# A change to a kernel

A Trainium2 kernel in raw Bass. Each change is traced through the code before it is run; then its result is given, and at the end why.

## The inputs

The reference program's inputs, by name, type and shape:

~~~text
L0_attn_x: float32 [4, 2048, 512]
L0_attn_wq: float32 [512, 512]
L0_attn_wk: float32 [512, 512]
L0_attn_wv: float32 [512, 512]
L0_attn_wo: float32 [512, 512]
L0_ffn_W_r: float32 [512, 512]
L0_ffn_W_k: float32 [512, 512]
L0_ffn_W_v: float32 [512, 512]
L0_ffn_mu_r: float32 [512]
L0_ffn_mu_k: float32 [512]
~~~

## The kernel

This version passes the check below. Parts that the changes do not touch are left out, as marked.

~~~python
from contextlib import ExitStack
import numpy as np
import concourse.bass as bass
from concourse import mybir
F32 = mybir.dt.float32
F32R = mybir.dt.float32r
ALU = mybir.AluOpType
ACT = mybir.ActivationFunctionType
AX_X = mybir.AxisListType.X
P = 128
C = 512
KB = C // P
H = 16
D = C // H
HG = P // D
G = H // HG
UNROLL = 4
T = 512
J = T // P
WK, WQ, WV, WO, FK, FR, FV = range(7)
LN_EPS = 1e-5
DEN_EPS = 1e-6
class BlockNorm:
    def __init__(self, ctx, nc, sem):
        def sb(name, shape):
            return ctx.enter_context(nc.sbuf_tensor(name, shape, F32))
        self.nc = nc
        self.constants = sb("constants_sb", [P, 3, P])
        self.eye, self.upto, self.after = (self.constants[:, i, :] for i in range(3))
        self.power, self.epsilon, self.three_halves = sb("power", [P, J]), sb("epsilon", [P, J]), sb("three_halves", [P, J])
        self.x1 = [sb(f"x1_sb{i}", [P, J, C]) for i in range(2)]
        self.stats, self.mean_var = sb("f_stats", [P, J, 6]), sb("f_mean_var", [P, J, 2])
        self.rstd, self.xn = sb("f_rstd", [P, 4, J]), sb("f_xn", [P, J, C])
        self.x1_loaded = [sem(f"x1_loaded{i}") for i in range(2)]
        self.stats_done, self.meanvar_ready = sem("f_stats_done"), sem("f_meanvar_ready")
        self.rstd_step, self.rstd_ready, self.xn_ready = sem("f_rstd_step"), sem("f_rstd_ready"), sem("f_xn_ready")
    def statistics(self, dve, slot, loads):
        dve.wait_ge(self.x1_loaded[slot], loads)
        for j in range(J):
            last = self.nc.vector.bn_stats(self.stats[:, j, :], self.x1[slot][:, j, :])
        last.then_inc(self.stats_done, 1)
    def mean_and_variance(self):
        for j in range(J):
            last = self.nc.vector.bn_aggr(self.mean_var[:, j, :], self.stats[:, j, :])
        last.then_inc(self.meanvar_ready, 1)
    def normalize(self, dve, slot, count, tiles=range(J)):
        dve.wait_ge(self.rstd_ready, count)
        for j in tiles:
            last = self.nc.vector.tensor_scalar(self.xn[:, j, :], self.x1[slot][:, j, :], self.mean_var[:, j, 0:1],
                                                self.rstd[:, 3, j:j + 1], ALU.subtract, ALU.mult)
        if J - 1 in tiles:
            last.then_inc(self.xn_ready, 1)
    def inverse_deviation(self, pool, count):
        pool.wait_ge(self.meanvar_ready, count)
        inverse_square_root(self.nc, pool, self.mean_var[:, :, 1], [self.rstd[:, i, :] for i in range(4)],
                            self.power[:], self.epsilon[:], self.three_halves[:], self.rstd_step, self.rstd_ready, count)
def inverse_square_root(nc, pool, variance, columns, power, epsilon, three_halves, step, done, count):
    var, y, t, result = columns
    nc.gpsimd.tensor_tensor(var, variance, epsilon, ALU.add).then_inc(step, 1)
    pool.wait_ge(step, 6 * count - 5)
    nc.gpsimd.tensor_tensor(y, var, power, ALU.pow).then_inc(step, 1)
    pool.wait_ge(step, 6 * count - 4)
    nc.gpsimd.tensor_tensor(t, y, y, ALU.mult).then_inc(step, 1)
    pool.wait_ge(step, 6 * count - 3)
    nc.gpsimd.tensor_tensor(t, t, var, ALU.mult).then_inc(step, 1)
    pool.wait_ge(step, 6 * count - 2)
    nc.gpsimd.tensor_tensor(t, t, power, ALU.mult).then_inc(step, 1)
# ... lines 68 to 71 left out
class SplitWeights:
    def __init__(self, ctx, nc, sem, matrices):
        self.nc, self.matrices, self.raw = nc, matrices, {}
        self.hi = [ctx.enter_context(nc.sbuf_tensor(f"w_hi{i}", [P, KB, C], F32R)) for i in range(4)]
        self.lo = [ctx.enter_context(nc.sbuf_tensor(f"w_lo{i}", [P, KB, C], F32R)) for i in range(4)]
        self.loaded = [[sem(f"w_loaded{i}{j}") for j in range(2)] for i in range(4)]
        self.hi_ready, self.lo_ready = sem("w_hi_ready"), sem("w_lo_ready")
    def load(self, sp, i):
        for k in range(KB):
            sp.dma_start(self.raw[i][k], self.matrices[i][k * P:(k + 1) * P, :]).then_inc(self.loaded[i % 4][k // 2], 16)
    def high(self, act, i, k):
        act.wait_ge(self.loaded[i % 4][k // 2], 32 * (i // 4 + 1))
        self.nc.scalar.copy(self.hi[i % 4][:, k, :], self.raw[i][k]).then_inc(self.hi_ready, 1)
    def low(self, engine, operations, i, k):
        engine.wait_ge(self.hi_ready, i * KB + k + 1)
        operations.tensor_tensor(self.lo[i % 4][:, k, :], self.raw[i][k], self.hi[i % 4][:, k, :].bitcast(F32),
                                 ALU.subtract).then_inc(self.lo_ready, 1)
class KeyMix:
    def __init__(self, ctx, nc, sem):
        def sb(name, shape, dt=F32):
            return ctx.enter_context(nc.sbuf_tensor(name, shape, dt))
# ... lines 93 to 98 left out
        self.mu_loaded, self.rest_ready, self.carried = sem("mu_loaded"), sem("rest_ready"), sem("carried")
# ... lines 100 to 102 left out
    def gather(self, act, psum, k, count):
        act.wait_ge(self.xT_in_psum[k], count)
        act.wait_ge(self.carried, count)
        self.nc.scalar.copy(self.xT[:, k, 1:T + 1], psum[:]).then_inc(self.xT_ready[k], 1)
    def part_of_previous(self, act, m, k, count):
        act.wait_ge(self.xT_ready[k], count)
        self.nc.scalar.activation(self.part[m][k % 2][:], self.xT[:, k, 0:T], ACT.Copy,
                                  scale=self.rest[:, m, k:k + 1]).then_inc(self.part_ready[m], 1)
    def high(self, act, m, k, count):
        act.wait_ge(self.mixed_ready[m], count * KB - (KB - 1 - k))
        self.nc.scalar.copy(self.m_hi[m][:, k, :], self.mixed[m][k % 2][:]).then_inc(self.m_hi_ready[m], 1)
    def mix(self, dve, m, k, count):
        dve.wait_ge(self.part_ready[m], count * KB - (KB - 1 - k))
        if k >= 2:
            dve.wait_ge(self.m_ready[m][k - 2], count)
        self.nc.vector.scalar_tensor_tensor(self.mixed[m][k % 2][:], self.xT[:, k, 1:T + 1], self.mu[:, m, k:k + 1],
                                            self.part[m][k % 2][:], ALU.mult, ALU.add).then_inc(self.mixed_ready[m], 1)
    def low(self, dve, m, k, count):
        dve.wait_ge(self.m_hi_ready[m], count * KB - (KB - 1 - k))
        self.nc.vector.tensor_tensor(self.m_lo[m][:, k, :], self.mixed[m][k % 2][:], self.m_hi[m][:, k, :].bitcast(F32),
                                     ALU.subtract).then_inc(self.m_ready[m][k], 1)
def within(tile, ahead, tiles):
    return not isinstance(tile, int) or tile + ahead < tiles
def attention_phase(nc, sem, norm, weights, mixer, x, mu, tables, consts, x1_dram):
    B, L, _ = x.shape
    tiles = B * L // P
    per_batch = L // P
# ... lines 130 to 133 left out
    eye = norm.eye
    with ExitStack() as ctx:
        def sb(name, shape, dt=F32):
            return ctx.enter_context(nc.sbuf_tensor(name, shape, dt))
        def bank(name):
            return ctx.enter_context(nc.psum_tensor(name, [P, 512], F32))
        w_hi, w_lo = weights.hi, weights.lo
        table_sb = sb("table_sb", [P, per_batch + 1, 2 * D])
        tri_r = sb("tri_r", [P, 2 * P], F32R)
        zeros_r = sb("zeros_r", [P, C], F32R)
        x_sb = [sb(f"x_sb{u}", [P, C]) for u in range(UNROLL)]
        stats = [sb(f"stats{u}", [P, 6]) for u in range(2)]
        mean_var = [sb(f"mean_var{u}", [P, 2]) for u in range(2)]
        rstd = [sb(f"rstd{u}", [P, 4]) for u in range(2)]
        xn = sb("xn", [P, C])
        xnT_hi = [sb(f"xnT_hi{u}", [P, KB, P], F32R) for u in range(2)]
        xnT_lo = [sb(f"xnT_lo{u}", [P, KB, P], F32R) for u in range(2)]
        k_cos, k_sin, k_sum = sb("k_cos", [P, C]), sb("k_sin", [P, C]), sb("k_sum", [P, C])
        q_cos, q_sin, q_sum = sb("q_cos", [P, C]), sb("q_sin", [P, C]), sb("q_sum", [P, C])
        k_nat = [sb(f"k_nat{u}", [P, C]) for u in range(2)]
        k_hi, k_lo = sb("k_hi", [P, C], F32R), sb("k_lo", [P, C], F32R)
        q_nat, q_norm, v_nat = sb("q_nat", [P, C]), sb("q_norm", [P, C]), sb("v_nat", [P, C])
        prod = sb("prod", [P, C])
        den = sb("den", [P, 3, H])
        kT_pair = [sb(f"kT_pair{i}", [P, G, P], F32R) for i in range(2)]
        qT = sb("qT", [P, G, P])
        qx_hi = [sb(f"qx_hi{i}", [P, G, 2, P], F32R) for i in range(2)]
        qx_lo = [sb(f"qx_lo{i}", [P, G, 2, P], F32R) for i in range(2)]
# ... lines 162 to 165 left out
        bank4, bank5, kcum, kv = bank("bank4"), bank("bank5"), bank("kcum"), bank("kv")
        xnT_ps, outT_ps = bank2, bank0
        attn_ps = bank1
        kT_ps, qT_ps = bank2, bank5
        k_ps, v_ps, q_ps = bank3, bank3, bank4
        score_ps = [bank0, bank1, bank2, bank5]
        consts_loaded, table_loaded, tables_loaded = sem("consts_loaded"), sem("table_loaded"), sem("tables_loaded")
        tri_ready, consts_set, zeros_set = sem("tri_ready"), sem("consts_set"), sem("zeros_set")
        x_loaded = [sem(f"x_loaded{u}") for u in range(UNROLL)]
        x1_stored = [sem(f"x1_stored{u}") for u in range(UNROLL)]
        stats_done, meanvar_ready, rstd_ready = sem("stats_done"), sem("meanvar_ready"), sem("rstd_ready")
        rstd_step = sem("rstd_step")
        xn_ready = sem("xn_ready")
        xnT_in_psum, xnT_hi_ready, xnT_ready = sem("xnT_in_psum"), sem("xnT_hi_ready"), sem("xnT_ready")
        k_in_psum, q_in_psum, v_in_psum = sem("k_in_psum"), sem("q_in_psum"), sem("v_in_psum")
        k_rotated, q_rotated = sem("k_rotated"), sem("q_rotated")
        k_summed, q_summed = sem("k_summed"), sem("q_summed")
        k_ready, k_hi_ready, k_split, k_split_used = sem("k_ready"), sem("k_hi_ready"), sem("k_split"), sem("k_split_used")
        q_ready, v_ready = sem("q_ready"), sem("v_ready")
        kcum_ready, kcum_used = sem("kcum_ready"), sem("kcum_used")
        den_step, q_normed = sem("den_step"), sem("q_normed")
        kT_in_psum, kT_ready = sem("kT_in_psum"), sem("kT_ready")
        kT_hi_ready = [sem(f"kT_hi_ready{i}") for i in range(2)]
        qT_in_psum, qx_ready, qT_ready = sem("qT_in_psum"), sem("qx_ready"), sem("qT_ready")
        qx_doubled = [sem(f"qx_doubled{i}") for i in range(2)]
        qx_hi_ready = sem("qx_hi_ready")
        kv_ready, state_ready = sem("kv_ready"), sem("state_ready")
# ... lines 193 to 198 left out
        def heads(ap):
            return ap.rearrange("p (h d) -> p h d", d=D)
# ... lines 201 to 207 left out
        def split3(psum, lhs_hi, lhs_lo, rhs_hi, rhs_lo, start, stop):
            nc.tensor.matmul(psum, lhs_hi, rhs_hi, start=start, stop=False)
            nc.tensor.matmul(psum, lhs_lo, rhs_hi, start=False, stop=False)
            return nc.tensor.matmul(psum, lhs_hi, rhs_lo, start=False, stop=stop)
        @block.sync
        def _(sp):
            sp.dma_start(x_sb[0][:], x_tiles[0, :, :]).then_inc(x_loaded[0], 16)
            sp.dma_start(norm.constants[:, :, :], consts).then_inc(consts_loaded, 16)
            weights.load(sp, WK)
            sp.dma_start(x_sb[1][:], x_tiles[1, :, :]).then_inc(x_loaded[1], 16)
            weights.load(sp, WQ)
            sp.dma_start(table_sb[:, 0:1, :], tables[:, 0:1, :]).then_inc(table_loaded, 16)
            weights.load(sp, WV)
            sp.dma_start(table_sb[:, 1:, :], tables[:, 1:, :]).then_inc(tables_loaded, 16)
            sp.dma_start(x_sb[2][:], x_tiles[2, :, :]).then_inc(x_loaded[2], 16)
            weights.load(sp, WO)
            sp.dma_start(x_sb[3][:], x_tiles[3, :, :]).then_inc(x_loaded[3], 16)
            sp.dma_start(mixer.mu[:, :, :], mu).then_inc(mixer.mu_loaded, 16)
            def store(tile, turn, u):
                sp.wait_ge(x1_ready, tile + 2)
                sp.dma_start(x1_tiles[bass.ds(tile, 1), :, :].rearrange("o p c -> (o p) c"),
                             x_sb[u][:]).then_inc(x1_stored[u], 16)
                sp.wait_ge(x1_stored[u], 16 * turn + 16)
            def turns(first, last):
                with sp.Fori(first, last) as turn:
                    for u in range(UNROLL):
                        tile = turn * UNROLL + u
                        store(tile, turn, u)
                        sp.dma_start(x_sb[u][:], x_tiles[bass.ds(tile + UNROLL, 1), :, :].rearrange("o p c -> (o p) c")).then_inc(x_loaded[u], 16)
            turns(0, inner)
            sp.wait_ge(weights.lo_ready, 4 * KB)
            sp.dma_start(norm.x1[0][:, :, :], x1_blocks[0, :, :, :]).then_inc(norm.x1_loaded[0], 16)
            turns(inner, tiles // UNROLL - 1)
            for u in range(UNROLL):
                if u == UNROLL - 2:
                    sp.wait_ge(k_in_psum, tiles)
                    weights.load(sp, FK)
                store(tiles - UNROLL + u, tiles // UNROLL - 1, u)
                if u == UNROLL - 2:
                    for done in (q_in_psum, k_ready, q_ready, xnT_in_psum, k_rotated, q_rotated):
                        sp.wait_ge(done, tiles)
                    weights.load(sp, FR)
                    sp.wait_ge(weights.lo_ready, 5 * KB)
                    sp.dma_start(norm.x1[1][:, :, :], x1_blocks[1, :, :, :]).then_inc(norm.x1_loaded[1], 16)
                    sp.wait_ge(v_in_psum, tiles)
                    sp.wait_ge(mixer.xT_in_psum[KB - 1], 1)
                    weights.load(sp, FV)
        @block.tensor
        def _(pe):
            def transpose_xn():
                for k in range(KB):
                    last = nc.tensor.transpose(xnT_ps[:, k * P:(k + 1) * P], xn[:, k * P:(k + 1) * P], eye)
                last.then_inc(xnT_in_psum, 1)
            def project(psum, slot, w, blocks=range(KB)):
                for k in blocks:
                    last = split3(psum[:], xnT_hi[slot][:, k, :], xnT_lo[slot][:, k, :],
                                  w_hi[w][:, k, :], w_lo[w][:, k, :], k == 0, k == KB - 1)
                return last
            def keep_clock_up(products):
                for _ in range(products):
                    nc.tensor.matmul(kv[:], zeros_r[:, 0:P], zeros_r[:], start=True, stop=True, skip_group_check=True)
            def transpose_block(features, tile):
                for k in features:
                    if k == 0:
                        pe.wait_ge(norm.xn_ready, 1)
                        pe.wait_ge(v_ready, tile + 1)
                    elif k == 1:
                        pe.wait_ge(q_rotated, tile + 1)
                    else:
                        pe.wait_ge(mixer.xT_ready[k - 2], 1)
                    for j in range(J):
                        last = nc.tensor.transpose(xT_ps[k % 2][:, j * P:(j + 1) * P], norm.xn[:, j, k * P:(k + 1) * P], eye)
                    last.then_inc(mixer.xT_in_psum[k], 1)
            def step(tile, u):
                ahead, here = (u + 1) % 2, u % 2
                pe.wait_ge(k_ready, tile + 1)
                if within(tile, 1, tiles):
                    pe.wait_ge(xnT_ready, tile + 2)
                for g in range(G):
                    last = nc.tensor.transpose(kT_ps[:, g * P:(g + 1) * P], k_nat[here][:, g * P:(g + 1) * P], eye)
                last.then_inc(kT_in_psum, 1)
                pe.wait_ge(k_split, tile + 1)
                nc.tensor.matmul(kcum[:], tri_r[:, 0:P], k_hi[:], start=False, stop=False, skip_group_check=True)
                nc.tensor.matmul(kcum[:], tri_r[:, 0:P], k_lo[:], start=False, stop=True,
                                 skip_group_check=True).then_inc(kcum_ready, 1)
                if within(tile, 1, tiles):
                    pe.wait_ge(v_ready, tile + 1)
                    project(k_ps, ahead, WK).then_inc(k_in_psum, 1)
                    pe.wait_ge(kcum_used, tile + 1)
                    nc.tensor.matmul(kcum[:], tri_r[:, P:2 * P], k_hi[:], start=False, stop=False, skip_group_check=True)
                    nc.tensor.matmul(kcum[:], tri_r[:, P:2 * P], k_lo[:], start=False, stop=True,
                                     skip_group_check=True).then_inc(k_split_used, 1)
                else:
                    transpose_block(range(0, 2), tile)
                    pe.wait_ge(state_ready, tile + 1)
                    keep_clock_up(8)
                pe.wait_ge(q_normed, tile + 1)
                pe.wait_ge(scores_free[3], tile + 1)
# ... lines 306 to 362 left out
                last.then_inc(attn_ready, 1)
            pe.wait_ge(consts_set, 1)
            keep_clock_up(11)
            pe.wait_ge(consts_loaded, 16)
# ... lines 367 to 369 left out
            def first_project(psum, w):
                for k in range(KB):
                    pe.wait_ge(weights.lo_ready, w * KB + k + 1)
                    last = split3(psum[:], xnT_hi[0][:, k, :], xnT_lo[0][:, k, :],
                                  w_hi[w][:, k, :], w_lo[w][:, k, :], k == 0, k == KB - 1)
                return last
            first_project(k_ps, WK).then_inc(k_in_psum, 1)
            first_project(q_ps, WQ).then_inc(q_in_psum, 1)
            pe.wait_ge(xn_ready, 2)
            transpose_xn()
            pe.wait_ge(k_rotated, 1)
            first_project(v_ps, WV).then_inc(v_in_psum, 1)
            pe.wait_ge(tri_ready, 1)
            def empty_sums():
                nc.tensor.matmul(kcum[:], zeros_r[:, 0:P], zeros_r[:], start=True, stop=True, skip_group_check=True)
                nc.tensor.matmul(kv[:], zeros_r[:, 0:P], zeros_r[:], start=True, stop=True,
                                 skip_group_check=True).then_inc(kv_ready, 1)
            with pe.Fori(0, B - 1) as b:
                empty_sums()
                with pe.Fori(0, inner) as turn:
                    for u in range(UNROLL):
                        step(b * per_batch + turn * UNROLL + u, u)
            empty_sums()
            with pe.Fori(0, inner - 1) as turn:
                for u in range(UNROLL):
                    step((B - 1) * per_batch + turn * UNROLL + u, u)
            for u in range(UNROLL):
                step(tiles - UNROLL + u, u)
            keep_clock_up(16)
        @block.scalar
        def _(act):
            def xnT_high(slot, count):
                act.wait_ge(xnT_in_psum, count)
                nc.scalar.copy(xnT_hi[slot][:, :, :].rearrange("p k n -> p (k n)"), xnT_ps[:]).then_inc(xnT_hi_ready, 1)
            def keys(slot, count):
                act.wait_ge(k_summed, count)
                nc.scalar.activation(k_nat[slot][:], k_sum[:], ACT.Relu).then_inc(k_ready, 1)
                act.wait_ge(k_ready, count)
                nc.scalar.copy(k_hi[:], k_nat[slot][:]).then_inc(k_hi_ready, 1)
            def queries(count):
                act.wait_ge(q_summed, count)
                nc.scalar.activation(q_nat[:], q_sum[:], ACT.Relu).then_inc(q_ready, 1)
            def values(count):
                act.wait_ge(v_in_psum, count)
                nc.scalar.copy(v_nat[:], v_ps[:]).then_inc(v_ready, 1)
            def step(b, tile, u):
                last_tile = not within(tile, 1, tiles)
                act.wait_ge(kT_in_psum, tile + 1)
                for i in range(2):
                    nc.scalar.copy(kT_pair[i][half[i], :, :].rearrange("p g n -> p (g n)"),
                                   kT_ps[half[i], :]).then_inc(kT_hi_ready[i], 1)
                act.wait_ge(kv_ready, tile + b + 1)
                for q in range(HG):
                    own = slice(q * D, (q + 1) * D)
                    last = nc.scalar.copy(state[own, :, own], kv[own, 0:G * D].rearrange("p (g n) -> p g n", g=G))
                last.then_inc(state_ready, 1)
                if last_tile:
                    for k in range(2):
                        mixer.gather(act, xT_ps[k], k, 1)
                    for k in range(2):
                        mixer.part_of_previous(act, 1, k, 1)
                act.wait_ge(qT_in_psum, tile + 1)
                for q in range(HG):
                    own = slice(q * D, (q + 1) * D)
                    nc.scalar.copy(qx_hi[q // 2][own, :, q % 2, :],
                                   qT_ps[own, :].rearrange("p (g n) -> p g n", g=G)).then_inc(qx_hi_ready, 1)
                for q in range(HG):
                    own, other = slice(q * D, (q + 1) * D), slice((q + 2) % 4 * D, ((q + 2) % 4 + 1) * D)
                    act.wait_ge(qx_hi_ready, HG * tile + q + 1)
                    last = nc.scalar.copy(qx_hi[q // 2][other, :, q % 2, :], qx_hi[q // 2][own, :, q % 2, :])
                    if q % 2:
                        last.then_inc(qx_doubled[q // 2], 1)
                act.wait_ge(qx_ready, tile + 1)
                nc.scalar.copy(qT[:, :, :].rearrange("p g n -> p (g n)"), qT_ps[:]).then_inc(qT_ready, 1)
                if last_tile:
                    for k in range(2, 4):
                        mixer.gather(act, xT_ps[k % 2], k, 1)
                    for k in range(2):
                        mixer.high(act, 1, k, 1)
                    for k in range(2, 4):
                        mixer.part_of_previous(act, 1, k, 1)
                    for k in range(2):
                        weights.high(act, FR, k)
                else:
                    act.wait_ge(k_split_used, tile + 1)
                    keys((u + 1) % 2, tile + 2)
                    act.wait_ge(q_normed, tile + 1)
                    queries(tile + 2)
                act.wait_ge(outT_in_psum, tile + 1)
                nc.scalar.copy(oT_hi[:, :, :].rearrange("p g n -> p (g n)"), outT_ps[:]).then_inc(oT_hi_ready, 1)
                if last_tile:
                    for k in range(2, 4):
                        weights.high(act, FR, k)
                    for k in range(2, 4):
                        mixer.high(act, 1, k, 1)
                else:
                    values(tile + 2)
                if within(tile, 2, tiles):
                    xnT_high(u % 2, tile + 3)
                elif not last_tile:
                    for k in range(KB):
                        weights.high(act, FK, k)
# ... lines 472 to 474 left out
                weights.high(act, WK, k)
            for w in (WQ, WV):
                for k in range(KB):
                    weights.high(act, w, k)
            xnT_high(1, 2)
            act.wait_ge(consts_loaded, 16)
            nc.scalar.copy(tri_r[:].rearrange("p (o n) -> p o n", o=2), norm.constants[:, 1:3, :]).then_inc(tri_ready, 1)
            keys(0, 1)
            values(1)
            for k in range(KB):
                weights.high(act, WO, k)
            queries(1)
            act.wait_ge(consts_set, 1)
            act.wait_ge(zeros_set, 1)
            with act.Fori(0, B - 1) as b:
                with act.Fori(0, inner) as turn:
# ... lines 491 to 499 left out
        def _(dve):
            def normalize_stats(slot, loads):
                dve.wait_ge(x_loaded[slot], loads)
                nc.vector.bn_stats(stats[slot % 2][:], x_sb[slot][:]).then_inc(stats_done, 1)
            def mean_and_variance(slot):
                nc.vector.bn_aggr(mean_var[slot % 2][:], stats[slot % 2][:]).then_inc(meanvar_ready, 1)
            def normalize(slot, count):
                dve.wait_ge(rstd_ready, count)
                nc.vector.tensor_scalar(xn[:], x_sb[slot][:], mean_var[slot % 2][:, 0:1], rstd[slot % 2][:, 3:4],
                                        ALU.subtract, ALU.mult).then_inc(xn_ready, 1)
            def xnT_low(slot, count):
                dve.wait_ge(xnT_hi_ready, count)
                nc.vector.tensor_tensor(xnT_lo[slot][:, :, :].rearrange("p k n -> p (k n)"), xnT_ps[:],
                                        xnT_hi[slot][:, :, :].rearrange("p k n -> p (k n)").bitcast(F32),
                                        ALU.subtract).then_inc(xnT_ready, 1)
            def rotate(psum, by_cos, by_sin, position, done):
                pair = table_sb[:, bass.ds(position, 1), :] if not isinstance(position, int) else table_sb[:, position:position + 1, :]
# ... lines 517 to 522 left out
            def step(turn, tile, all_turn, u):
# ... lines 524 to 566 left out
                                            ALU.mult).then_inc(scores_free[g], 1)
                if within(tile, 2, tiles):
                    normalize((u + 2) % UNROLL, tile + 3)
                if last_tile:
                    for k in range(2):
                        mixer.low(dve, 1, k, 1)
                dve.wait_ge(oT_hi_ready, tile + 1)
                nc.vector.tensor_tensor(oT_lo[:, :, :].rearrange("p g n -> p (g n)"), outT_ps[:],
                                        oT_hi[:, :, :].rearrange("p g n -> p (g n)").bitcast(F32),
                                        ALU.subtract).then_inc(oT_ready, 1)
                if within(tile, 2, tiles):
                    xnT_low(u % 2, tile + 3)
                if isinstance(tile, int) and not last_tile:
# ... lines 580 to 592 left out
                dve.wait_ge(attn_ready, tile + 1)
                nc.vector.tensor_tensor(x_sb[u][:], x_sb[u][:], attn_ps[:], ALU.add).then_inc(x1_ready, 1)
                if last_tile:
                    for k in range(1, KB):
# ... lines 597 to 602 left out
            nc.vector.memset(state[:, :, :], 0.0)
            nc.vector.memset(zeros_r[:].bitcast(F32), 0.0).then_inc(consts_set, 1)
            def first_stats(u):
                normalize_stats(u, 16)
                dve.wait_ge(stats_done, u + 1)
                mean_and_variance(u)
# ... lines 609 to 629 left out
            dve.wait_ge(consts_loaded, 16)
            dve.wait_ge(zeros_set, 1)
            dve.wait_ge(mixer.mu_loaded, 16)
            nc.vector.tensor_scalar(mixer.rest[:, :, :], mixer.mu[:, :, :], -1.0, 1.0, ALU.mult, ALU.add).then_inc(mixer.rest_ready, 1)
            nc.vector.memset(mixer.xT[:, :, 0:1], 0.0).then_inc(mixer.carried, 1)
            with dve.Fori(0, B - 1) as b:
                with dve.Fori(0, inner) as turn:
                    for u in range(UNROLL):
                        step(turn, b * per_batch + turn * UNROLL + u, b * inner + turn, u)
            norm.statistics(dve, 0, 16)
            dve.wait_ge(norm.stats_done, 1)
            norm.mean_and_variance()
            with dve.Fori(0, inner - 1) as turn:
                for u in range(UNROLL):
                    step(turn, (B - 1) * per_batch + turn * UNROLL + u, (B - 1) * inner + turn, u)
            for u in range(UNROLL):
                step(inner - 1, tiles - UNROLL + u, tiles // UNROLL - 1, u)
        @block.gpsimd
        def _(pool):
            def inverse_deviation(slot, count):
                pool.wait_ge(meanvar_ready, count)
                inverse_square_root(nc, pool, mean_var[slot][:, 1:2], [rstd[slot][:, i:i + 1] for i in range(4)],
                                    norm.power[:, 0:1], norm.epsilon[:, 0:1], norm.three_halves[:, 0:1],
                                    rstd_step, rstd_ready, count)
            def keys(count):
                pool.wait_ge(k_rotated, count)
                nc.gpsimd.tensor_tensor(k_sum[:], k_cos[:], k_sin[:], ALU.add).then_inc(k_summed, 1)
            def queries(count):
                pool.wait_ge(q_rotated, count)
                nc.gpsimd.tensor_tensor(q_sum[:], q_cos[:], q_sin[:], ALU.add).then_inc(q_summed, 1)
            def keys_low(slot, count):
                pool.wait_ge(k_hi_ready, count)
                nc.gpsimd.tensor_tensor(k_lo[:], k_nat[slot][:], k_hi[:].bitcast(F32), ALU.subtract).then_inc(k_split, 1)
            def step(tile, u):
                if within(tile, 2, tiles):
                    inverse_deviation(u % 2, tile + 3)
                if within(tile, 1, tiles):
                    pool.wait_ge(k_ready, tile + 1)
                    keys(tile + 2)
                    pool.wait_ge(q_ready, tile + 1)
                    queries(tile + 2)
                    keys_low((u + 1) % 2, tile + 2)
            pool.wait_ge(consts_set, 1)
            inverse_deviation(0, 1)
            inverse_deviation(1, 2)
            for i in range(2):
                nc.gpsimd.memset(qx_hi[i][:, :, :, :].bitcast(F32), 0.0)
                last = nc.gpsimd.memset(qx_lo[i][:, :, :, :].bitcast(F32), 0.0)
            last.then_inc(zeros_set, 1)
            keys(1)
            keys_low(0, 1)
            queries(1)
            pool.wait_ge(weights.lo_ready, 3 * KB)
            for k in range(KB):
                weights.low(pool, nc.gpsimd, WO, k)
            with pool.Fori(0, B - 1) as b:
                with pool.Fori(0, inner) as turn:
                    for u in range(UNROLL):
                        step(b * per_batch + turn * UNROLL + u, u)
            norm.inverse_deviation(pool, 1)
            with pool.Fori(0, inner - 1) as turn:
                for u in range(UNROLL):
                    step((B - 1) * per_batch + turn * UNROLL + u, u)
            for u in range(UNROLL):
                step(tiles - UNROLL + u, u)
def mix_phase(nc, sem, norm, weights, mixer, x1_dram, out, blocks_per_batch):
    N = blocks_per_batch
    blocks = x1_dram.shape[0] // T
    B = blocks // N
# ... lines 699 to 701 left out
    with ExitStack() as ctx:
        def sb(name, shape, dt=F32):
            return ctx.enter_context(nc.sbuf_tensor(name, shape, dt))
        w_hi, w_lo = weights.hi, weights.lo
        KEYS, RECEPTANCE, VALUES = FK % 4, FR % 4, FV % 4
# ... lines 707 to 717 left out
        xT_ps = [ctx.enter_context(nc.psum_tensor(f"xT_ps{i}", [P, 512], F32)) for i in range(2)]
        k_ps = [ctx.enter_context(nc.psum_tensor(f"f_k_ps{i}", [P, 512], F32)) for i in range(2)]
        xT_ps += k_ps
        r_ps = [ctx.enter_context(nc.psum_tensor(f"f_r_ps{i}", [P, 512], F32)) for i in range(2)]
        v_ps = [ctx.enter_context(nc.psum_tensor(f"f_v_ps{i}", [P, 512], F32)) for i in range(2)]
        def sems(name):
            return [sem(f"{name}{i}") for i in range(4)]
# ... lines 725 to 728 left out
        def split3(psum, lhs_hi, lhs_lo, rhs_hi, rhs_lo, start, stop):
            nc.tensor.matmul(psum, lhs_hi, rhs_hi, start=start, stop=False)
            nc.tensor.matmul(psum, lhs_lo, rhs_hi, start=False, stop=False)
            return nc.tensor.matmul(psum, lhs_hi, rhs_lo, start=False, stop=stop)
        @block.sync
        def _(sp):
            def store(n, j):
                sp.wait_ge(result_ready[j], n + 1 + (j >= 2))
                sp.dma_start(out_tiles[bass.ds(n * J + j, 1), :, :].rearrange("o p c -> (o p) c"), result[j % 2][:]).then_inc(stored[j], 16)
            with sp.Fori(0, blocks // 2 - 1) as pair:
                for i in range(2):
                    n = pair * 2 + i
                    for j in range(J):
                        store(n, j)
                    sp.dma_start(x1_sb[i][:, :, :], x1_blocks[bass.ds(n + 2, 1), :, :, :].rearrange("o p j c -> (o p) j c")).then_inc(x1_loaded[i], 16)
            for i in range(2):
                for j in range(J):
                    store(blocks - 2 + i, j)
                if i == 0:
                    sp.dma_start(x1_sb[0][:, :, :], x1_blocks[0, :, :, :]).then_inc(x1_loaded[0], 16)
            sp.wait_ge(x1_loaded[0], 16 * (blocks // 2) + 16)
            for j in range(J):
                sp.wait_ge(stored[j], 16 * (blocks + (j >= 2)))
        @block.tensor
        def _(pe):
            def transposes(n):
                pe.wait_ge(xn_ready, n + 1)
                for k in range(KB):
                    if k >= 2:
                        pe.wait_ge(relu_done[k], n + 1)
                    for j in range(J):
                        last = nc.tensor.transpose(xT_ps[k][:, j * P:(j + 1) * P], xn[:, j, k * P:(k + 1) * P], norm.eye)
                    last.then_inc(mixer.xT_in_psum[k], 1)
            def step(n):
                for m in range(KB):
                    pe.wait_ge(relu_done[(m + 2) % 4], n + 1)
                    for k in range(KB):
                        if m == 0:
                            pe.wait_ge(m_ready[1][k], n + 1)
                        last = split3(k_ps[m % 2][:], w_hi[KEYS][:, k, m * P:(m + 1) * P], w_lo[KEYS][:, k, m * P:(m + 1) * P],
                                      m_hi[1][:, k, :], m_lo[1][:, k, :], k == 0, k == KB - 1)
                    last.then_inc(k_in_psum[m], 1)
                for j in range(J):
                    tok = slice(j * P, (j + 1) * P)
                    pe.wait_ge(gate_ready[(j + 2) % 4], n + 1)
                    if j == 0:
                        pe.wait_ge(weights.lo_ready, 7 * KB)
                    for k in range(KB):
                        if j == 0:
                            pe.wait_ge(m_ready[0][k], n + 1)
                        last = split3(r_ps[j % 2][:], m_hi[0][:, k, tok], m_lo[0][:, k, tok],
                                      w_hi[RECEPTANCE][:, k, :], w_lo[RECEPTANCE][:, k, :], k == 0, k == KB - 1)
                    last.then_inc(r_in_psum[j], 1)
                transposes(n + 1)
                for j in range(J):
                    tok = slice(j * P, (j + 1) * P)
                    pe.wait_ge(gated_ready[(j + 2) % 4], n + 1 + (j >= 2))
                    for k in range(KB):
                        if j == 0:
                            pe.wait_ge(ka_ready[k], n + 1 + (k >= 2))
                        last = split3(v_ps[j % 2][:], ka_hi[:, k, tok], ka_lo[:, k, tok],
                                      w_hi[VALUES][:, k, :], w_lo[VALUES][:, k, :], k == 0, k == KB - 1)
                    last.then_inc(v_in_psum[j], 1)
            for i in (2, 3):
                pe.sem_inc(relu_done[i], 1)
                pe.sem_inc(gate_ready[i], 1)
            pe.wait_ge(weights.lo_ready, 5 * KB)
            with pe.Fori(0, B) as b:
                for i in range(N):
                    step(b * N + i)
        @block.scalar
        def _(act):
            def mix_keys(count):
                mixer.part_of_previous(act, 1, 0, count)
                for k in range(KB):
                    if k + 1 < KB:
                        mixer.part_of_previous(act, 1, k + 1, count)
                    mixer.high(act, 1, k, count)
            def step(n):
                mixer.part_of_previous(act, 0, 0, n + 1)
                for k in range(KB):
                    if k + 1 < KB:
                        mixer.part_of_previous(act, 0, k + 1, n + 1)
                    mixer.high(act, 0, k, n + 1)
                    act.wait_ge(k_in_psum[k], n + 1)
                    nc.scalar.activation(k_relu[k % 2][:], k_ps[k % 2][:], ACT.Relu).then_inc(relu_done[k], 1)
                    if k >= 1:
                        act.wait_ge(square_done[k - 1], n + 1)
                        nc.scalar.copy(ka_hi[:, k - 1, :], k_square[(k - 1) % 2][:]).then_inc(ka_hi_ready[k - 1], 1)
                act.wait_ge(square_done[KB - 1], n + 1)
                nc.scalar.copy(ka_hi[:, KB - 1, :], k_square[(KB - 1) % 2][:]).then_inc(ka_hi_ready[KB - 1], 1)
                for j in range(J):
                    act.wait_ge(r_in_psum[j], n + 1)
                    act.wait_ge(gated_ready[j], n + 1)
                    nc.scalar.activation(gate[:, j, :], r_ps[j % 2][:], ACT.Sigmoid).then_inc(gate_ready[j], 1)
                for k in range(KB):
                    mixer.gather(act, xT_ps[k], k, n + 2)
                mix_keys(n + 2)
            for k in range(KB):
                weights.high(act, FV, k)
            with act.Fori(0, B) as b:
                for i in range(N):
                    step(b * N + i)
        @block.vector
        def _(dve):
            def activation_low(k, count):
                dve.wait_ge(ka_hi_ready[k], count)
                nc.vector.tensor_tensor(ka_lo[:, k, :], k_square[k % 2][:], ka_hi[:, k, :].bitcast(F32),
                                        ALU.subtract).then_inc(ka_ready[k], 1)
            def apply_gate(j, n):
                dve.wait_ge(v_in_psum[j], n + 1)
                dve.wait_ge(gate_ready[j], n + 1 + (j >= 2))
                dve.wait_ge(result_ready[(j + 2) % 4], n + 1)
                nc.vector.tensor_tensor(gated[j % 2][:], v_ps[j % 2][:], gate[:, j, :], ALU.mult).then_inc(gated_ready[j], 1)
            def step(n, i, loads):
                mixer.mix(dve, 0, 0, n + 1)
                for k in range(KB):
                    if k + 1 < KB:
                        mixer.mix(dve, 0, k + 1, n + 1)
                    mixer.low(dve, 0, k, n + 1)
                    if 1 <= k < KB - 1:
                        activation_low(k - 1, n + 1)
                slot = (i + 1) % 2
                norm.statistics(dve, slot, loads)
                activation_low(KB - 2, n + 1)
                dve.wait_ge(norm.stats_done, n + 2)
                if i + 1 < N:
                    nc.vector.tensor_copy(xT[:, :, 0:1], xT[:, :, T:T + 1]).then_inc(mixer.carried, 1)
                else:
                    nc.vector.memset(xT[:, :, 0:1], 0.0).then_inc(mixer.carried, 1)
                norm.mean_and_variance()
                activation_low(KB - 1, n + 1)
                norm.normalize(dve, slot, n + 2)
                mixer.mix(dve, 1, 0, n + 2)
                mixer.mix(dve, 1, 1, n + 2)
                mixer.low(dve, 1, 0, n + 2)
                apply_gate(0, n)
                mixer.mix(dve, 1, 2, n + 2)
                mixer.low(dve, 1, 1, n + 2)
                apply_gate(1, n)
                mixer.mix(dve, 1, 3, n + 2)
                mixer.low(dve, 1, 2, n + 2)
                mixer.low(dve, 1, 3, n + 2)
                apply_gate(2, n)
                apply_gate(3, n)
            for j in range(J):
                dve.sem_inc(gated_ready[j], 1)
            for k in range(KB):
                weights.low(dve, nc.vector, FV, k)
            with dve.Fori(0, B) as b:
                for i in range(N):
                    step(b * N + i, i, (b * (N // 2) + (i + 1) // 2) * 16 + 16)
        @block.gpsimd
        def _(pool):
            def step(n, i):
                for m in range(KB):
                    pool.wait_ge(relu_done[m], n + 1 + (m >= 2))
                    pool.wait_ge(ka_ready[(m + 2) % 4], n + 1)
                    nc.gpsimd.tensor_tensor(k_square[m % 2][:], k_relu[m % 2][:], k_relu[m % 2][:], ALU.mult).then_inc(square_done[m], 1)
                norm.inverse_deviation(pool, n + 2)
                for j in range(J):
                    pool.wait_ge(gated_ready[j], n + 2)
                    pool.wait_ge(stored[(j + 2) % 4], n * 16 + 16)
                    nc.gpsimd.tensor_tensor(result[j % 2][:], gated[j % 2][:], x1_sb[i % 2][:, j, :], ALU.add).then_inc(result_ready[j], 1)
            for i in (2, 3):
                pool.sem_inc(ka_ready[i], 1)
                pool.sem_inc(result_ready[i], 1)
                pool.sem_inc(stored[i], 16)
            with pool.Fori(0, B) as b:
                for i in range(N):
                    step(b * N + i, i)
def layer(nc, x, wq, wk, wv, wo, w_r, w_k, w_v, mu, tables, consts, out):
    B, L, _ = x.shape
    x1_dram = nc.dram_tensor("x1_dram", [B * L, C], F32, kind="Internal").ap()
    with ExitStack() as ctx:
        def sem(name):
            return ctx.enter_context(nc.semaphore(name))
        weights = SplitWeights(ctx, nc, sem, [wk, wq, wv, wo, w_k, w_r, w_v])
        norm, mixer = BlockNorm(ctx, nc, sem), KeyMix(ctx, nc, sem)
        attention_phase(nc, sem, norm, weights, mixer, x, mu, tables, consts, x1_dram)
        mix_phase(nc, sem, norm, weights, mixer, x1_dram, out, L // 512)
def constants(length):
# ... lines 911 to 913 left out
    cos, sin = np.cos(angle), np.sin(angle)
    row = np.concatenate([np.repeat(cos, 2, axis=1), np.stack([-sin, sin], axis=-1).reshape(length, D)], axis=1)
    table = row.reshape(length // P, P, 2 * D).transpose(1, 0, 2)
    table = np.ascontiguousarray(np.concatenate([table, table[:, :1]], axis=1))
    at = np.arange(P)
    upto = (at[:, None] <= at[None, :]).astype(np.float32)
    after = np.float32(1.0) - upto
    return {"tables": table, "consts": np.stack([np.eye(P, dtype=np.float32), upto, after], axis=1)}
def kernel(L0_attn_x, L0_attn_wq, L0_attn_wk, L0_attn_wv, L0_attn_wo, L0_ffn_W_r, L0_ffn_W_k, L0_ffn_W_v,
           L0_ffn_mu_r, L0_ffn_mu_k):
    import concourse.bacc as bacc
    from concourse.bass_utils import run_bass_kernel_spmd
    x = np.asarray(L0_attn_x)
    arrays = {
        "x": x, "wq": np.asarray(L0_attn_wq), "wk": np.asarray(L0_attn_wk), "wv": np.asarray(L0_attn_wv),
        "wo": np.asarray(L0_attn_wo),
        "w_r": np.asarray(L0_ffn_W_r).T, "w_k": np.asarray(L0_ffn_W_k).T, "w_v": np.asarray(L0_ffn_W_v).T,
        "mu": np.stack([np.asarray(L0_ffn_mu_r), np.asarray(L0_ffn_mu_k)]).reshape(2, KB, P).transpose(2, 0, 1),
        **constants(x.shape[1]),
    }
    arrays = {name: np.ascontiguousarray(a) for name, a in arrays.items()}
    nc = bacc.Bacc("TRN2", target_bir_lowering=False, num_devices=1)
    ins = {name: nc.dram_tensor(f"in_{name}", a.shape, F32, kind="ExternalInput").ap() for name, a in arrays.items()}
    out = nc.dram_tensor("out", x.shape, F32, kind="ExternalOutput").ap()
    layer(nc, out=out, **ins)
    got = run_bass_kernel_spmd(nc, [{f"in_{name}": a for name, a in arrays.items()}], core_ids=[0])
    return got.results[0]["out"]
~~~

## The check

Each version is built for the chip and then run in the instruction-level simulator with its race detector on. The run must end, and the outputs must be finite and agree with the reference within bounds. A version can fail by a data race, a semaphore race, a deadlock, NaN or inf, wrong values, a read of memory that it has not written, or a refusal by the build. The simulator fills memory that was never written with NaN and refuses most reads of bytes that still belong to an earlier tile.

## Change 1, to the kernel above

~~~diff
--- before.py
+++ after.py
@@ -26,7 +26,7 @@
             return ctx.enter_context(nc.sbuf_tensor(name, shape, F32))
         self.nc = nc
         self.constants = sb("constants_sb", [P, 3, P])
-        self.eye, self.upto, self.after = (self.constants[:, i, :] for i in range(3))
+        self.eye, self.upto = (self.constants[:, i, :] for i in range(2))
         self.power, self.epsilon, self.three_halves = sb("power", [P, J]), sb("epsilon", [P, J]), sb("three_halves", [P, J])
         self.x1 = [sb(f"x1_sb{i}", [P, J, C]) for i in range(2)]
         self.stats, self.mean_var = sb("f_stats", [P, J, 6]), sb("f_mean_var", [P, J, 2])
@@ -139,7 +139,8 @@
             return ctx.enter_context(nc.psum_tensor(name, [P, 512], F32))
         w_hi, w_lo = weights.hi, weights.lo
         table_sb = sb("table_sb", [P, per_batch + 1, 2 * D])
-        tri_r = sb("tri_r", [P, 2 * P], F32R)
+        sums_r = sb("sums_r", [P, 2, P], F32R)
+        sum_upto, sum_carried = sums_r[:, 0, :], sums_r[:, 1, :]
         zeros_r = sb("zeros_r", [P, C], F32R)
         x_sb = [sb(f"x_sb{u}", [P, C]) for u in range(UNROLL)]
         stats = [sb(f"stats{u}", [P, 6]) for u in range(2)]
@@ -152,6 +153,7 @@
         q_cos, q_sin, q_sum = sb("q_cos", [P, C]), sb("q_sin", [P, C]), sb("q_sum", [P, C])
         k_nat = [sb(f"k_nat{u}", [P, C]) for u in range(2)]
         k_hi, k_lo = sb("k_hi", [P, C], F32R), sb("k_lo", [P, C], F32R)
+        carry_raw, carry = sb("carry_raw", [P, C]), sb("carry", [P, C], F32R)
         q_nat, q_norm, v_nat = sb("q_nat", [P, C]), sb("q_norm", [P, C]), sb("v_nat", [P, C])
         prod = sb("prod", [P, C])
         den = sb("den", [P, 3, H])
@@ -170,7 +172,7 @@
         k_ps, v_ps, q_ps = bank3, bank3, bank4
         score_ps = [bank0, bank1, bank2, bank5]
         consts_loaded, table_loaded, tables_loaded = sem("consts_loaded"), sem("table_loaded"), sem("tables_loaded")
-        tri_ready, consts_set, zeros_set = sem("tri_ready"), sem("consts_set"), sem("zeros_set")
+        sums_ready, consts_set, zeros_set = sem("sums_ready"), sem("consts_set"), sem("zeros_set")
         x_loaded = [sem(f"x_loaded{u}") for u in range(UNROLL)]
         x1_stored = [sem(f"x1_stored{u}") for u in range(UNROLL)]
         stats_done, meanvar_ready, rstd_ready = sem("stats_done"), sem("meanvar_ready"), sem("rstd_ready")
@@ -180,9 +182,10 @@
         k_in_psum, q_in_psum, v_in_psum = sem("k_in_psum"), sem("q_in_psum"), sem("v_in_psum")
         k_rotated, q_rotated = sem("k_rotated"), sem("q_rotated")
         k_summed, q_summed = sem("k_summed"), sem("q_summed")
-        k_ready, k_hi_ready, k_split, k_split_used = sem("k_ready"), sem("k_hi_ready"), sem("k_split"), sem("k_split_used")
+        k_ready, k_hi_ready, k_split = sem("k_ready"), sem("k_hi_ready"), sem("k_split")
         q_ready, v_ready = sem("q_ready"), sem("v_ready")
         kcum_ready, kcum_used = sem("kcum_ready"), sem("kcum_used")
+        carry_copied, carry_hi_ready, carry_ready = sem("carry_copied"), sem("carry_hi_ready"), sem("carry_ready")
         den_step, q_normed = sem("den_step"), sem("q_normed")
         kT_in_psum, kT_ready = sem("kT_in_psum"), sem("kT_ready")
         kT_hi_ready = [sem(f"kT_hi_ready{i}") for i in range(2)]
@@ -278,25 +281,22 @@
                     for j in range(J):
                         last = nc.tensor.transpose(xT_ps[k % 2][:, j * P:(j + 1) * P], norm.xn[:, j, k * P:(k + 1) * P], eye)
                     last.then_inc(mixer.xT_in_psum[k], 1)
-            def step(tile, u):
+            def step(b, tile, u):
                 ahead, here = (u + 1) % 2, u % 2
+                pe.wait_ge(carry_ready, tile + b + 1)
+                pe.wait_ge(k_split, tile + 1)
+                nc.tensor.matmul(kcum[:], sum_carried, carry[:], start=True, stop=False)
+                nc.tensor.matmul(kcum[:], sum_upto, k_hi[:], start=False, stop=False)
+                nc.tensor.matmul(kcum[:], sum_upto, k_lo[:], start=False, stop=True).then_inc(kcum_ready, 1)
                 pe.wait_ge(k_ready, tile + 1)
                 if within(tile, 1, tiles):
                     pe.wait_ge(xnT_ready, tile + 2)
                 for g in range(G):
                     last = nc.tensor.transpose(kT_ps[:, g * P:(g + 1) * P], k_nat[here][:, g * P:(g + 1) * P], eye)
                 last.then_inc(kT_in_psum, 1)
-                pe.wait_ge(k_split, tile + 1)
-                nc.tensor.matmul(kcum[:], tri_r[:, 0:P], k_hi[:], start=False, stop=False, skip_group_check=True)
-                nc.tensor.matmul(kcum[:], tri_r[:, 0:P], k_lo[:], start=False, stop=True,
-                                 skip_group_check=True).then_inc(kcum_ready, 1)
                 if within(tile, 1, tiles):
                     pe.wait_ge(v_ready, tile + 1)
                     project(k_ps, ahead, WK).then_inc(k_in_psum, 1)
-                    pe.wait_ge(kcum_used, tile + 1)
-                    nc.tensor.matmul(kcum[:], tri_r[:, P:2 * P], k_hi[:], start=False, stop=False, skip_group_check=True)
-                    nc.tensor.matmul(kcum[:], tri_r[:, P:2 * P], k_lo[:], start=False, stop=True,
-                                     skip_group_check=True).then_inc(k_split_used, 1)
                 else:
                     transpose_block(range(0, 2), tile)
                     pe.wait_ge(state_ready, tile + 1)
@@ -379,22 +379,21 @@
             transpose_xn()
             pe.wait_ge(k_rotated, 1)
             first_project(v_ps, WV).then_inc(v_in_psum, 1)
-            pe.wait_ge(tri_ready, 1)
-            def empty_sums():
-                nc.tensor.matmul(kcum[:], zeros_r[:, 0:P], zeros_r[:], start=True, stop=True, skip_group_check=True)
+            pe.wait_ge(sums_ready, 1)
+            def empty_sum():
                 nc.tensor.matmul(kv[:], zeros_r[:, 0:P], zeros_r[:], start=True, stop=True,
                                  skip_group_check=True).then_inc(kv_ready, 1)
             with pe.Fori(0, B - 1) as b:
-                empty_sums()
+                empty_sum()
                 with pe.Fori(0, inner) as turn:
                     for u in range(UNROLL):
-                        step(b * per_batch + turn * UNROLL + u, u)
-            empty_sums()
+                        step(b, b * per_batch + turn * UNROLL + u, u)
+            empty_sum()
             with pe.Fori(0, inner - 1) as turn:
                 for u in range(UNROLL):
-                    step((B - 1) * per_batch + turn * UNROLL + u, u)
+                    step(B - 1, (B - 1) * per_batch + turn * UNROLL + u, u)
             for u in range(UNROLL):
-                step(tiles - UNROLL + u, u)
+                step(B - 1, tiles - UNROLL + u, u)
             keep_clock_up(16)
         @block.scalar
         def _(act):
@@ -423,6 +422,11 @@
                     own = slice(q * D, (q + 1) * D)
                     last = nc.scalar.copy(state[own, :, own], kv[own, 0:G * D].rearrange("p (g n) -> p g n", g=G))
                 last.then_inc(state_ready, 1)
+                if not last_tile:
+                    act.wait_ge(kcum_used, tile + 1)
+                    nc.scalar.copy(carry_raw[P - D:P, :], kcum[P - D:P, :]).then_inc(carry_copied, 1)
+                    act.wait_ge(carry_copied, tile + 1)
+                    nc.scalar.copy(carry[P - D:P, :], carry_raw[P - D:P, :]).then_inc(carry_hi_ready, 1)
                 if last_tile:
                     for k in range(2):
                         mixer.gather(act, xT_ps[k], k, 1)
@@ -451,7 +455,7 @@
                     for k in range(2):
                         weights.high(act, FR, k)
                 else:
-                    act.wait_ge(k_split_used, tile + 1)
+                    act.wait_ge(kcum_ready, tile + 1)
                     keys((u + 1) % 2, tile + 2)
                     act.wait_ge(q_normed, tile + 1)
                     queries(tile + 2)
@@ -478,7 +482,7 @@
                     weights.high(act, w, k)
             xnT_high(1, 2)
             act.wait_ge(consts_loaded, 16)
-            nc.scalar.copy(tri_r[:].rearrange("p (o n) -> p o n", o=2), norm.constants[:, 1:3, :]).then_inc(tri_ready, 1)
+            nc.scalar.copy(sums_r[:, :, :], norm.constants[:, 1:3, :]).then_inc(sums_ready, 1)
             keys(0, 1)
             values(1)
             for k in range(KB):
@@ -664,6 +668,9 @@
                 if within(tile, 2, tiles):
                     inverse_deviation(u % 2, tile + 3)
                 if within(tile, 1, tiles):
+                    pool.wait_ge(carry_hi_ready, tile + 1)
+                    nc.gpsimd.tensor_tensor(carry[P - 2 * D:P - D, :], carry_raw[P - D:P, :], carry[P - D:P, :].bitcast(F32),
+                                            ALU.subtract).then_inc(carry_ready, 1)
                     pool.wait_ge(k_ready, tile + 1)
                     keys(tile + 2)
                     pool.wait_ge(q_ready, tile + 1)
@@ -676,6 +683,7 @@
                 nc.gpsimd.memset(qx_hi[i][:, :, :, :].bitcast(F32), 0.0)
                 last = nc.gpsimd.memset(qx_lo[i][:, :, :, :].bitcast(F32), 0.0)
             last.then_inc(zeros_set, 1)
+            nc.gpsimd.memset(carry[:].bitcast(F32), 0.0).then_inc(carry_ready, 1)
             keys(1)
             keys_low(0, 1)
             queries(1)
@@ -686,6 +694,9 @@
                 with pool.Fori(0, inner) as turn:
                     for u in range(UNROLL):
                         step(b * per_batch + turn * UNROLL + u, u)
+                pool.wait_ge(carry_ready, (b + 1) * (per_batch + 1))
+                zeros = zeros_r[P - 2 * D:P, :].bitcast(F32)
+                nc.gpsimd.tensor_tensor(carry[P - 2 * D:P, :], zeros, zeros, ALU.add).then_inc(carry_ready, 1)
             norm.inverse_deviation(pool, 1)
             with pool.Fori(0, inner - 1) as turn:
                 for u in range(UNROLL):
@@ -917,8 +928,9 @@
     table = np.ascontiguousarray(np.concatenate([table, table[:, :1]], axis=1))
     at = np.arange(P)
     upto = (at[:, None] <= at[None, :]).astype(np.float32)
-    after = np.float32(1.0) - upto
-    return {"tables": table, "consts": np.stack([np.eye(P, dtype=np.float32), upto, after], axis=1)}
+    carried = np.zeros((P, P), dtype=np.float32)
+    carried[[3 * P // 4 - 1, P - 1]] = 1.0
+    return {"tables": table, "consts": np.stack([np.eye(P, dtype=np.float32), upto, carried], axis=1)}
 def kernel(L0_attn_x, L0_attn_wq, L0_attn_wk, L0_attn_wv, L0_attn_wo, L0_ffn_W_r, L0_ffn_W_k, L0_ffn_W_v,
            L0_ffn_mu_r, L0_ffn_mu_k):
     import concourse.bacc as bacc
~~~

### Trace

1. Hunks in order.
- `BlockNorm`: the name `self.after` is dropped; `constants` stays [P, 3, P].
- `tri_r` becomes `sums_r` [P, 2, P] F32R, with views `sum_upto` and `sum_carried`.
- New SBUF tensors `carry_raw` (F32) and `carry` (F32R), each [P, C].
- `tri_ready` is renamed `sums_ready`; `k_split_used` is removed; `carry_copied`, `carry_hi_ready`, `carry_ready` are added.
- PE `step` takes `b`; three `kcum` matmuls move to its top, the first with `start=True`; the `after` matmuls and `pe.wait_ge(kcum_used, tile + 1)` go.
- `empty_sum` no longer zeroes `kcum`.
- ACT copies `kcum[96:128]` to `carry_raw`, then to `carry[96:128]`; `keys` now waits on `kcum_ready`.
- ACT prologue copies the constants into `sums_r`.
- Pool writes the low part into `carry[64:96]`, memsets `carry` once, and zeroes `carry[64:128]` after each batch but the last.
- The host constant `carried` has rows 95 and 127 set to one.

2. Arithmetic. D = 32, so `P - D` = 96 and `P - 2 * D` = 64. Row 127 of `kcum` is the running total after the tile. Its high part lands in `carry[127]`, its low part in `carry[95]`. `sum_carried.T @ carry` adds rows 95 and 127 into every output row, which is the old `after` result. The `start=True` matmul covers all 128 partitions and the whole bank, and the next two accumulate. The values agree.

3. First writes. `carry` is wholly memset in the Pool prologue with `then_inc(carry_ready, 1)`, and PE tile 0 waits `carry_ready >= 1`. `carry_raw[96:128]` is read only after `carry_copied` or `carry_hi_ready`. `sums_r` is read after `pe.wait_ge(sums_ready, 1)`. `zeros_r` is covered by `pool.wait_ge(consts_set, 1)`. No unwritten bytes are read.

4. Operands. `kcum[96:128]` is read by ACT, which has PSUM access. The Pool subtract takes both inputs from partition 96 and writes from partition 64. Is a shifted output legal? The Trainium skill, "GPSIMD Engine Reference", gives each core 16 partitions for ordinary compute, yet also speaks of a Pool instruction reading partitions that another core wrote. The Trainium skill does not say whether this form is refused, so it remains a smaller risk. SBUF grows by 4 KiB per partition; the total cannot be formed.

5. Counts of `carry_ready`, with n = `per_batch`. The prologue gives 1, each non-last tile adds 1, each batch end but the last adds 1. After Pool's step t of batch b the value is t + b + 2. PE at tile t waits for t + b + 1. Batch 0: tile 0 needs 1, tile 1 needs 2, the subtract of tile 0. At the boundary Pool waits `(b + 1) * (per_batch + 1)` = n + 1, the subtract of tile n − 1, then zeroes and raises n + 2; PE at tile n, b = 1 needs n + 2. A middle tile n + 1 needs n + 3, the subtract of tile n. The last tile T − 1 needs T − 1 + B, which is (T − 2) + (B − 1) + 2. All increments come from Pool, and every count matches.

6. Is there a cycle? PE top of tile t needs Pool's subtract and `keys_low` of step t − 1. The subtract needs `carry_hi_ready` t, from ACT step t − 1, which needs `kT_in_psum` t from the early part of PE step t − 1, `kv_ready` from PE before that step, and `kcum_used` t from DVE. The DVE lines that raise `kcum_used` are left out. Pool's `inverse_deviation` precedes the subtract and needs DVE only. ACT's later `keys` waits on `k_summed`, which Pool issues after the subtract, and the subtract needs only the earlier ACT copies. The printed lines show no cycle.

7. Removed `pe.wait_ge(kcum_used, tile + 1)`: can the `start=True` matmul of tile t + 1 overwrite `kcum` under a reader? It waits `carry_ready` t + b + 2, which follows `carry_hi_ready` t + 1, `carry_copied` t + 1 and `act.wait_ge(kcum_used, tile + 1)`. Both the DVE read and the ACT read are complete. The same wait keeps ACT and DVE off the bank together.

8. Removed `k_split_used`. The last PE readers of `k_hi` and `k_lo` are now the top matmuls, ending in `kcum_ready`. The Trainium skill, "TensorE: Matmul & The Clock Gate", states that matmuls finish in program order, so that increment covers all three. ACT waits `kcum_ready` t + 1 before `keys`, and Pool's `keys_low` follows `k_hi_ready` t + 2. PE's read of `carry` is likewise finished before ACT rewrites it, given that `kcum_used` follows `kcum_ready`, as its role in the old code implies.

9. ACT rewrite of `carry_raw` and `carry[96:128]` at tile t + 1 against Pool's subtract of tile t, which reads them. The chain runs `carry_ready` to PE matmul, `kcum_ready`, DVE, `kcum_used` t + 2, ACT. The batch-end zeroing waits for its own engine's subtract through `carry_ready`, and the subtract follows ACT's write. ACT's next write follows the zeroing by the same chain.

10. Neighbours on Pool. The prologue used to end the memsets with `last.then_inc(zeros_set, 1)`; the new memset follows it with a separate semaphore and touches other bytes. The first subtract writes `carry[64:96]` after `carry_hi_ready` 1, which descends from PE's wait on `carry_ready` 1. The inserted wait only delays `keys` and `queries`, whose own waits stand.

11. PSUM banks around the reordered PE code. The `kT_ps` transposes (bank2) keep `k_ready` and `xnT_ready`. Does any later matmul in the step rely on the dropped `kcum_used` wait? Matmuls after it write `qT_ps` and the score banks behind `pe.wait_ge(q_normed, tile + 1)`. `q_normed` is raised on DVE after the denominator formed from `kcum`, in lines left out. `project(k_ps, ...)` stood before the dropped wait already. `pe.wait_ge(k_split, tile + 1)` is now earlier, which only adds order.

12. Group check. The `kcum` matmuls drop `skip_group_check`, and now form a closed group: start, middle, stop, with all reads after the stop. Nothing interleaves in that bank. The old `empty_sums` write to `kcum` is gone, and `start=True` makes the first write.

13. Semaphore ordering. At the batch end PE waits for n + 2 while n + 1 arrives first; each value maps to one increment, and the zeroing is issued after Pool's wait on n + 1. Consecutive `carry_copied` and `carry_hi_ready` increments are separated by waits in the chain of step 9.

14. Weighing. Values, counts and first writes agree, and each removed wait is replaced by a chain. The riskiest new access is the `start=True` matmul over `kcum` against the ACT and DVE reads, closed by `pe.wait_ge(carry_ready, tile + b + 1)`. The remaining doubt is a build refusal of the partition-shifted Pool subtract or of SBUF space, which no printed line shows. The version is expected to pass.

Verdict before the run: it passes the check (chance of passing: 62 in 100).

### Result

The version failed with a data race.

~~~text
RaceCondition: Serialization hazard (Pool instruction with Q7 core 6 reading SBUF partitions 96-111 then Pool instruction with Q7 core 0 reading SBUF partitions 96-111): the earlier instruction is Pool instruction #38 and engine Pool is only synchronized with Pool instructions through #37 when the current instruction issues; two Q7 cores both reading, or both writing, the same 16 SBUF partitions at the same time can corrupt data and hang the Pool engine (seen on trn2 hardware). Make the Pool engine wait for the earlier instruction's completion before it issues the current one.
Earlier instruction:
I-3943 :  PL TensorTensor wait:S[rstd_step]>=R[Pool_tmp_3920] out=[dt.float32@rstd0_set+3:[[4, 128], [1, 1]]] in=[dt.float32@rstd0_set+2:[[4, 128], [1, 1]], dt.float32@rstd0_set+1:[[4, 128], [1, 1]]] op=AluOpType.mult  update:S[rstd_ready]++1
Current instruction:
I-3947 :  PL TensorTensor wait:S[carry_hi_ready]>=R[Pool_tmp_3944] out=[dt.float32r@carry_set+32768:[[512, 32], [1, 512]]] in=[dt.float32@carry_raw_set+49152:[[512, 32], [1, 512]], dt.float32@carry_set+49152:[[512, 32], [1, 512]]] op=AluOpType.subtract  update:S[carry_ready]++1
~~~

## Trying a fix

The earlier instruction is the last multiply of `inverse_deviation`, on 128 partitions, raising `rstd_ready`. The current one is the added subtract. Its inputs start at partition 96, so Q7 core 0 reads 96-111, which core 6 reads in the multiply; `carry_hi_ready` does not follow that multiply. The repair must wait for `rstd_ready` at tile + 3, inside the branch that raises it. The same slip lies behind the subtract: `keys` starts at partition 0 and its waits do not cover it. The subtract leaves `carry_ready` at tile + b + 2, so Pool's `step` needs `b`. The batch-end zeroing, starting at 64, also mismatches its neighbours, `keys_low` and `inverse_deviation`. Starting it at partition 0 keeps each core on its own partitions and needs no further count.

~~~diff
--- before.py
+++ after.py
@@ -665,11 +665,13 @@
                 pool.wait_ge(k_hi_ready, count)
                 nc.gpsimd.tensor_tensor(k_lo[:], k_nat[slot][:], k_hi[:].bitcast(F32), ALU.subtract).then_inc(k_split, 1)
-            def step(tile, u):
+            def step(b, tile, u):
                 if within(tile, 2, tiles):
                     inverse_deviation(u % 2, tile + 3)
+                    pool.wait_ge(rstd_ready, tile + 3)
                 if within(tile, 1, tiles):
                     pool.wait_ge(carry_hi_ready, tile + 1)
                     nc.gpsimd.tensor_tensor(carry[P - 2 * D:P - D, :], carry_raw[P - D:P, :], carry[P - D:P, :].bitcast(F32),
                                             ALU.subtract).then_inc(carry_ready, 1)
+                    pool.wait_ge(carry_ready, tile + b + 2)
                     pool.wait_ge(k_ready, tile + 1)
                     keys(tile + 2)
@@ -694,14 +696,14 @@
                 with pool.Fori(0, inner) as turn:
                     for u in range(UNROLL):
-                        step(b * per_batch + turn * UNROLL + u, u)
+                        step(b, b * per_batch + turn * UNROLL + u, u)
                 pool.wait_ge(carry_ready, (b + 1) * (per_batch + 1))
-                zeros = zeros_r[P - 2 * D:P, :].bitcast(F32)
-                nc.gpsimd.tensor_tensor(carry[P - 2 * D:P, :], zeros, zeros, ALU.add).then_inc(carry_ready, 1)
+                zeros = zeros_r[:].bitcast(F32)
+                nc.gpsimd.tensor_tensor(carry[:], zeros, zeros, ALU.add).then_inc(carry_ready, 1)
             norm.inverse_deviation(pool, 1)
             with pool.Fori(0, inner - 1) as turn:
                 for u in range(UNROLL):
-                    step((B - 1) * per_batch + turn * UNROLL + u, u)
+                    step(B - 1, (B - 1) * per_batch + turn * UNROLL + u, u)
             for u in range(UNROLL):
-                step(tiles - UNROLL + u, u)
+                step(B - 1, tiles - UNROLL + u, u)
 def mix_phase(nc, sem, norm, weights, mixer, x1_dram, out, blocks_per_batch):
     N = blocks_per_batch
~~~

The two waits count increments that Pool has already issued, so neither can deadlock. At tile `tiles - 2`, where the `rstd_ready` wait is absent, `carry_hi_ready` descends from PE's wait on `k_split` and covers the previous `keys_low`. The wider zeroing rewrites zeros after PE's last read of `carry` through the same chain. No space is added. The remaining risk is a hidden second fault, likely in the left-out lines around `kcum_used` or where later tensors reuse SBUF shifted by the new buffers. Chance of passing: 72 in 100.

The patched version passed the check.

The run confirms that the patched kernel passes in the simulator (no chip run); the zeroing hunk, and the wait before `keys`, were not tested alone. The patch cures the fault. It gives up the overlap of the subtract with its Pool neighbours. The cause's "its waits do not cover it" rests partly on left-out lines that raise `k_rotated`. `pool.wait_ge(carry_ready, (b + 1) * (per_batch + 1))` now repeats the last step's wait and could go.

## Why change 1 failed

The rule comes from the message: two Q7 cores must not both read, or both write, the same 16 partitions at once, even in different tensors. The Trainium skill, "GPSIMD Engine Reference", says that consecutive Pool instructions are no barrier between cores. Before the change every printed Pool instruction spanned partitions 0-127, so each core kept to its own 16 and this hazard called for no wait between neighbours. The message reports corruption and hangs on trn2 (chip not run).

The trace in hindsight. Step 4 picked out the right instruction but asked only "Is a shifted output legal?", and left it as "a smaller risk". Step 14 kept that as a possible build refusal; the build accepted it and the space. Step 14 also called the `start=True` matmul over `kcum` the "riskiest new access"; the patched version keeps that matmul unchanged. Step 4 cited the GPSIMD page without applying its warning about consecutive Pool instructions.

Step 10 compared neighbours by bytes only and closed with "The inserted wait only delays `keys` and `queries`". It assumed that instructions on different tensors need no order. Step 6 had noted that `inverse_deviation` precedes the subtract, but only for cycles.

The printed Pool `step` was enough to raise the question: it has operands that do not start at partition 0 between full-width instructions, and no Pool wait on either side for the instruction before. The counts of steps 5 and 13 hold. The patched version keeps the shifted subtract on Pool.

To carry over. When a change adds a GpSimd instruction, compare the start partitions of its operands with those of the Pool instructions before and after it. Where different cores would both read, or both write, the same 16 partitions, check that Pool first makes a wait that follows the completion of the earlier instruction, directly or through other engines, or an explicit drain, even where the two share no tensor.
